# A change to a kernel

A Trainium2 kernel in raw Bass. Each change is traced through the code before it is run; then its result is given, and at the end why.

## The inputs

The reference program's inputs, by name, type and shape:

~~~text
x: float32 [2, 256, 64, 64]
L0_conv_gn_weight: float32 [256]
L0_conv_gn_bias: float32 [256]
L0_conv_qkv_weight: float32 [768, 256]
L0_conv_qkv_bias: float32 [768]
L0_conv_proj_weight: float32 [256, 256]
L0_conv_proj_bias: float32 [256]
L1_conv_gamma0: float32 [256]
L1_conv_beta0: float32 [256]
L1_conv_w0: float32 [256, 256, 3, 3]
L1_conv_gamma1: float32 [256]
L1_conv_beta1: float32 [256]
L1_conv_w1: float32 [256, 256, 3, 3]
~~~

## The kernel

This version passes the check below. Parts that the changes do not touch are left out, as marked.

~~~python
from contextlib import ExitStack
import numpy as np
import concourse.bass as bass
from concourse import mybir
ALU = mybir.AluOpType
ACT = mybir.ActivationFunctionType
F32 = mybir.dt.float32
F16 = mybir.dt.float16
AX = mybir.AxisListType
RMAX = bass.bass_isa.ReduceOp.max
P = 128
B, C, H, W = 2, 256, 64, 64
CB = C // P
HEADS = 4
HD = C // HEADS
GROUPS = 32
N = H * W
TB = 512
NB = N // TB
KT = N // P
QT = TB // P
UNITS = 2 * QT * NB
PBUF = 4
TAPS = 9
PW = W + 2
ROWS = TB // W
EPS = 1e-5
GN_EPS = BN_EPS = EPS
SHIFT = 32768.0
RANGE = 4096.0
GN_MAX = float(np.sqrt(C // GROUPS * N))
BN_MAX = float(np.sqrt(B * N))
GW, GB, QKVB, PB, BN0, BN1 = 0, 2, 4, 10, 12, 16
NPAR = 20
IDENT, GAVG, MASK = 0, P, 2 * P
NCONST = 2 * P + TB
def units_of(kt):
    first = 3 * kt if kt < 8 else 24 + 2 * (kt - 8)
    return range(min(first, UNITS), min(first + (3 if kt < 8 else 2), UNITS))
class Shared:
    pass
def build(nc, x, qkv_t, proj_t, w0_t, w1_t, par_d, const_d, out):
    x1_d = nc.dram_tensor("x1_scratch", (B, CB, P, N), F32, kind="Internal").ap()
    with ExitStack() as top:
        def sem(name):
            return top.enter_context(nc.semaphore(name))
        def sb(stack, name, shape, dt=F32):
            return stack.enter_context(nc.sbuf_tensor(name, shape, dt))
        ps = top.enter_context(nc.psum_tensor("ps", [P, 8, TB], F32))
        ps_s = ps[:, 0:4, :].rearrange("p (s h) n -> p s h n", s=2)
        ps_max = ps[:, 4:6, :]
        ps_o = ps[:, 6, :]
        ps_misc = ps[:, 7, :]
        par = sb(top, "par", [P, NPAR])
        const = sb(top, "const", [P, NCONST])
        signs = [sb(top, f"signs{i}", [P, CB, TAPS, C], F16) for i in range(2)]
        proj_w = sb(top, "proj_w", [P, CB, C])
        ones = sb(top, "ones", [P, P])
        gn_a = sb(top, "gn_a", [P, B * CB])
        gn_b = sb(top, "gn_b", [P, B * CB])
        bound = sb(top, "bound", [P, 4])
        fscale = sb(top, "fscale", [P, 4])
        exp_scale = sb(top, "exp_scale", [P, 1])
        qk_bias = sb(top, "qk_bias", [P, 4])
        proj_bias = sb(top, "proj_bias", [P, CB])
        conv_scale = sb(top, "conv_scale", [P, 2])
        bn_st = sb(top, "bn_st", [P, CB, B * NB, 6])
        xt = sb(top, "xt", [P, 2, CB, TB])
        y32 = sb(top, "y32", [P, 2, 2, TB])
        x_used = sem("x_used")
        x_in = [sem("x_in0"), sem("x_in1")]
        pv_done = sem("pv_done")
        proj_ready = sem("proj_ready")
        conv_evac = sem("conv_evac")
        g = Shared()
        g.ps, g.ps_s, g.ps_max, g.ps_o, g.ps_misc, g.par, g.const = ps, ps_s, ps_max, ps_o, ps_misc, par, const
        g.signs, g.proj_w, g.ones, g.gn_a, g.gn_b, g.bound, g.fscale = signs, proj_w, ones, gn_a, gn_b, bound, fscale
        g.exp_scale, g.qk_bias, g.proj_bias, g.conv_scale, g.bn_st, g.xt, g.y32 = exp_scale, qk_bias, proj_bias, conv_scale, bn_st, xt, y32
        g.x_used, g.x_in, g.pv_done, g.proj_ready, g.conv_evac = x_used, x_in, pv_done, proj_ready, conv_evac
        prologue(nc, x, qkv_t, proj_t, w0_t, w1_t, par_d, const_d, g)
        attention(nc, x, qkv_t, x1_d, g)
        convolutions(nc, x1_d, out, g)
def prologue(nc, x, qkv_t, proj_t, w0_t, w1_t, par_d, const_d, g):
    par, const, ones = g.par, g.const, g.ones
    with ExitStack() as ctx:
        def sem(name):
            return ctx.enter_context(nc.semaphore(name))
        def sb(name, shape, dt=F32):
            return ctx.enter_context(nc.sbuf_tensor(name, shape, dt))
# ... lines 90 to 120 left out
        def _(sp):
            for i in range(B * CB):
                sp.dma_start(xf[:, i, :], x[i // CB, i % CB]).then_inc(xf_in[i], 16)
        @block.scalar
        def _(act):
            act.dma_start(par[:], par_d).then_inc(par_in, 16)
            act.dma_start(const[:], const_d).then_inc(const_in, 16)
            act.dma_start(wq[:].rearrange("p h c j o -> p h (c j o)"),
                          qkv_t.rearrange("h p n -> p h n")).then_inc(wq_in, 16)
            act.dma_start(g.proj_w[:], proj_t.rearrange("c p o -> p c o")).then_inc(proj_in, 16)
            for i, w in enumerate((w0_t, w1_t)):
                act.dma_start(wf[i][:].rearrange("p (c n) -> p c n", c=CB),
                              w.rearrange("c p n -> p c n")).then_inc(w_in[i], 16)
            act.wait_ge(wq_in, 16)
            nc.scalar.activation(wq_abs[:], wq[:], ACT.Abs).then_inc(wq_abs_ready, 1)
            for i in range(2):
                act.wait_ge(w_in[i], 16)
                nc.scalar.activation(g.signs[i][:].rearrange("p c t o -> p (c t o)"), wf[i][:], ACT.Sign)
                if i:
                    act.wait_ge(wsum_ready, 1)
                nc.scalar.activation(wabs[:], wf[i][:], ACT.Abs, accum_out=wsum[:, i:i + 1]).then_inc(wsum_ready, 1)
            act.wait_ge(var_ready, 1)
            nc.scalar.activation(std[:], var[:], ACT.Sqrt).then_inc(std_ready, 1)
        @block.gpsimd
        def _(pool):
            nc.gpsimd.memset(ones[:], 1.0).then_inc(ones_set, 1)
            pool.wait_ge(loc_ready, 1)
            nc.gpsimd.partition_all_reduce(g.bound[:], loc[:], P, RMAX).then_inc(bound_ready, 1)
        @block.tensor
        def _(pe):
            mm = nc.tensor.matmul
            pe.wait_ge(wq_abs_ready, 1)
            pe.wait_ge(xnb_ready, 1)
            for j in range(2):
                for hp in range(2):
                    for c in range(CB):
                        mm(g.ps_misc[:, 2 * j + hp:2 * j + hp + 1], wq_abs[:, hp, c, j, :], xnb[:, c:c + 1],
                           start=(c == 0), stop=(c == CB - 1))
            pe.wait_ge(proj_in, 16)
            for m in range(CB):
                for c in range(CB):
                    last = mm(g.ps_misc[:, 4 + m:5 + m], g.proj_w[:, c, m * P:(m + 1) * P],
                              par[:, QKVB + 4 + c:QKVB + 5 + c], start=(c == 0), stop=(c == CB - 1))
            last.then_inc(small_mm, 1)
            pe.wait_ge(wsum_ready, 2)
            pe.wait_ge(ones_set, 1)
            mm(g.ps[:, 0, 0:2], ones[:], wsum[:], start=True, stop=True).then_inc(wsum_mm, 1)
            pe.wait_ge(const_in, 16)
            pe.wait_ge(mv_ready, 1)
            mm(g.ps[:, 1, 0:2 * B * CB], const[:, GAVG:GAVG + P], mv[:].rearrange("p a b -> p (a b)"),
               start=True, stop=True).then_inc(gmean_mm, 1)
            pe.wait_ge(dev_ready, 1)
            mm(g.ps[:, 2, 0:B * CB], const[:, GAVG:GAVG + P], dev[:], start=True, stop=True).then_inc(gdev_mm, 1)
            pe.sem_inc(g.pv_done, 1)
            pe.sem_inc(g.proj_ready, 4)
        @block.vector
        def _(dve):
# ... lines 178 to 185 left out
            v.scalar_tensor_tensor(out=xnb[:], in0=apar[:, GW:GW + 2], scalar=GN_MAX, in1=apar[:, GB:GB + 2],
                                   op0=ALU.mult, op1=ALU.add).then_inc(xnb_ready, 1)
            bn = apar[:, BN0:BN0 + 8].rearrange("p (l k c) -> p l k c", l=2, k=2)
            step(v.scalar_tensor_tensor(out=cbound[:], in0=bn[:, :, 0, :], scalar=BN_MAX, in1=bn[:, :, 1, :],
# ... lines 190 to 193 left out
            step(v.tensor_reduce(loc[:, 0:2], qkb[:].rearrange("p (j h) -> p j h", j=2), AX.X, ALU.max))
            v.tensor_reduce(loc[:, 2:4], cbound[:], AX.X, ALU.max).then_inc(loc_ready, 1)
            for i in range(B * CB):
                dve.wait_ge(xf_in[i], 16)
# ... lines 198 to 200 left out
                last = v.bn_aggr(mv[:, i, :], gn_st[:, i].rearrange("p n s -> p (n s)"))
            last.then_inc(mv_ready, 1)
            dve.wait_ge(bound_ready, 1)
            step(v.tensor_scalar(g.bound[:], g.bound[:], 1e-6, None, ALU.max))
# ... lines 205 to 215 left out
            step(v.tensor_tensor(tmp[:], mv[:, :, 0], mvg[:, :, 0], ALU.subtract))
            v.tensor_tensor(dev[:], tmp[:], tmp[:], ALU.mult).then_inc(dev_ready, 1)
            dve.wait_ge(gdev_mm, 1)
            v.scalar_tensor_tensor(out=var[:], in0=g.ps[:, 2, 0:B * CB], scalar=GN_EPS, in1=mvg[:, :, 1],
                                   op0=ALU.add, op1=ALU.add).then_inc(var_ready, 1)
            dve.wait_ge(std_ready, 1)
            step(v.reciprocal(var[:], std[:]))
# ... lines 223 to 228 left out
def attention(nc, x, qkv_t, x1_d, g):
    xt, y32 = g.xt, g.y32
    ident = g.const[:, IDENT:IDENT + P]
    mask = g.const[0:QT, MASK:MASK + TB].rearrange("p (a n) -> p a n", a=QT)
    with ExitStack() as ctx:
        def sem(name):
            return ctx.enter_context(nc.semaphore(name))
        def sb(name, shape, dt=F32):
            return ctx.enter_context(nc.sbuf_tensor(name, shape, dt))
        k1 = [sb(f"k1{h}", [P, N], F16) for h in "ab"]
        k2 = [sb(f"k2{h}", [P, N], F16) for h in "ab"]
        q1 = [sb(f"q1{h}", [P, N], F16) for h in "ab"]
        q2 = [sb(f"q2{h}", [P, N], F16) for h in "ab"]
        vals = sb("vals", [P, KT, P])
        prob = sb("prob", [P, PBUF, 2 * TB])
        acc_dve = sb("acc_dve", [P, 2 * TB])
        acc_pool = sb("acc_pool", [P, 2 * TB])
        tot = sb("tot", [P, 2 * TB])
        o_raw = sb("o_raw", [P, TB])
        rec = sb("rec", [P, TB])
        o_all = sb("o_all", [P, CB, N])
        xn = sb("xn", [P, 2, CB, TB])
        wst = sb("wst", [P, CB, 3, P])
        pair_bias = sb("pair_bias", [P, 2])
        m_part = sb("m_part", [P, UNITS])
        m_max = sb("m_max", [P, 2 * QT])
        m_neg = sb("m_neg", [P, 2 * QT])
        x1t = sb("x1t", [P, 2, CB, TB])
        own = [slice(0, HD), slice(HD, P)]
        other = [slice(HD, P), slice(0, HD)]
        fixed_rows = sem("fixed_rows")
        w_staged = sem("w_staged")
        xn_ready = sem("xn_ready")
        y_ready = sem("y_ready")
        hi_ready = sem("hi_ready")
        split_done = sem("split_done")
        v_copied = sem("v_copied")
        s_ready = sem("s_ready")
        exp_done = sem("exp_done")
        dve_add, pool_add = sem("dve_add"), sem("pool_add")
        tot_ready = sem("tot_ready")
        sum_ready = sem("sum_ready")
        o_copied = sem("o_copied")
        rec_done = sem("rec_done")
        norm_done = sem("norm_done")
        mx_ready, mx_used = sem("mx_ready"), sem("mx_used")
# ... lines 275 to 283 left out
        block = ctx.enter_context(nc.Block())
        def cols(i, n=TB):
            return bass.ds(i * n, n)
        @block.sync
        def _(sp):
            with sp.Fori(0, B) as b:
                with sp.Fori(0, 2) as hp:
                    sp.wait_ge(g.proj_ready, 4 + (b * 2 + hp) * (3 * NB))
                    sp.dma_start(wst[:].rearrange("p c j o -> p (c j o)"), qkv_t[bass.ds(hp, 1)].rearrange(
                        "h p n -> (h p) n")).then_inc(w_staged, 16)
                    with sp.Fori(0, NB // 2) as n2:
                        for s in range(2):
                            sp.wait_ge(g.x_used, 1 + s + b * 24 + hp * 8 + n2 * 2)
                            sp.dma_start(xt[:, s], x[bass.ds(b, 1), :, :, cols(n2 * 2 + s)].rearrange(
                                "b c p n -> p (b c) n")).then_inc(g.x_in[s], 16)
                with sp.Fori(0, NB // 2) as n2:
                    for s in range(2):
                        sp.wait_ge(g.x_used, 17 + s + b * 24 + n2 * 2)
                        sp.dma_start(xt[:, s], x[bass.ds(b, 1), :, :, cols(n2 * 2 + s)].rearrange(
                            "b c p n -> p (b c) n")).then_inc(g.x_in[s], 16)
                    for s in range(2):
                        sp.wait_ge(x1_ready, (b * NB + n2 * 2 + s + 3) * CB)
                        sp.dma_start(x1_d[bass.ds(b, 1), :, :, cols(n2 * 2 + s)].rearrange("b c p n -> p (b c) n"),
                                     x1t[:, s]).then_inc(x1_out[s], 16)
            for s in range(2):
                sp.wait_ge(x1_out[s], 16 + 16 * B * NB // 2)
        @block.gpsimd
        def _(pool):
            for h in range(2):
                nc.gpsimd.memset(q2[h][other[h], :], 0.0).then_inc(fixed_rows, 1)
                nc.gpsimd.memset(k2[h][other[h], :], 0.0).then_inc(fixed_rows, 1)
            pool.wait_ge(fixed_rows, 4)
            for h in range(2):
                s0 = other[h].start
                nc.gpsimd.memset(k2[h][s0:s0 + QT, :], SHIFT).then_inc(fixed_rows, 1)
            def sums(it):
                for j in range(1, KT // 2):
                    pool.wait_ge(exp_done, it * KT + (2 * j + 1))
                    if j == 1:
                        pool.wait_ge(tot_ready, it + 1)
                    else:
                        pool.wait_ge(pool_add, it * 15 + (j - 1))
                    a = prob[:, 0] if j == 1 else acc_pool[:]
                    nc.gpsimd.tensor_tensor(acc_pool[:], a, prob[:, 2 * j % PBUF], ALU.add).then_inc(pool_add, 1)
                pool.wait_ge(pool_add, it * 15 + 15)
                pool.wait_ge(dve_add, it * 15 + 15)
                nc.gpsimd.tensor_tensor(tot[:], acc_pool[:], acc_dve[:], ALU.add).then_inc(tot_ready, 1)
            pool.sem_inc(tot_ready, 1)
            with pool.Fori(0, B * 2) as pair:
                with pool.Fori(0, NB) as qb:
                    sums(pair * NB + qb)
        @block.scalar
        def _(act):
            def project(b, hp, n2, s):
                pn = (b * 2 + hp) * NB + n2 * 2 + s
                for j, dst in enumerate((q1, k1)):
                    act.wait_ge(g.proj_ready, 4 + pn * 3 + j + 1)
                    act.wait_ge(split_done, 8 + pn * 8)
                    nc.scalar.activation(y32[:, s, j], g.ps_s[:, s, j], ACT.Identity,
                                         bias=pair_bias[:, j:j + 1],
                                         scale=g.fscale[:, j:j + 1]).then_inc(y_ready, 1)
                    act.wait_ge(y_ready, pn * 2 + (j + 1))
                    for h in range(2):
                        last = nc.scalar.activation(dst[h][own[h], cols(n2 * 2 + s)], y32[own[h], s, j], ACT.Copy)
                    last.then_inc(hi_ready, 1)
            def softmax(it, first):
                for kt in range(KT):
                    act.wait_ge(s_ready, it * KT + (kt + 1))
                    if kt >= PBUF or not first:
                        act.wait_ge(g.pv_done, 1 + it * KT + (kt - PBUF + 1))
                        act.wait_ge(dve_add if kt % 2 else pool_add,
                                    it * 15 + (max((kt - PBUF) // 2, 1) if kt >= PBUF else kt // 2 - 1))
                    nc.scalar.activation(prob[:, kt % PBUF], g.ps_s[:, kt % 2].rearrange("p h n -> p (h n)"),
                                         ACT.Exp, scale=g.exp_scale[:]).then_inc(exp_done, 1)
                act.wait_ge(g.pv_done, 1 + it * KT + KT)
                if not first:
                    act.wait_ge(norm_done, it)
                nc.scalar.activation(o_raw[:], g.ps_o, ACT.Copy).then_inc(o_copied, 1)
            act.sem_inc(split_done, 16)
            with act.Fori(0, B) as b:
                with act.Fori(0, 2) as hp:
                    it0 = (b * 2 + hp) * NB
                    for j in range(2):
                        last = nc.scalar.activation(pair_bias[:, j:j + 1], g.qk_bias[:, bass.ds(hp + 2 * j, 1)], ACT.Copy)
                    last.then_inc(bias_ready, 1)
                    act.wait_ge(bias_ready, b * 2 + hp + 1)
                    act.wait_ge(g.pv_done, 1 + it0 * KT)
                    with act.Fori(0, NB // 2) as n2:
                        for s in range(2):
# ... lines 373 to 377 left out
        def _(pe):
            mm = nc.tensor.matmul
            def project(b, hp, n2, s):
                pn = (b * 2 + hp) * NB + n2 * 2 + s
                pe.wait_ge(w_staged, 16 * (b * 2 + hp + 1))
                pe.wait_ge(xn_ready, (pn + 1) * CB)
                pe.wait_ge(split_done, 8 + pn * 8)
                for j in range(2):
                    for c in range(CB):
                        last = mm(g.ps_s[:, s, j], wst[:, c, j, :], xn[:, s, c, :], start=(c == 0), stop=(c == CB - 1))
                    last.then_inc(g.proj_ready, 1)
                pe.wait_ge(v_copied, 1 + pn)
                for t in range(QT):
                    for c in range(CB):
                        last = mm(g.ps_max[:, s, t * P:(t + 1) * P], xn[:, s, c, t * P:(t + 1) * P], wst[:, c, 2, :],
                                  start=(c == 0), stop=(c == CB - 1))
                last.then_inc(g.proj_ready, 1)
            def max_unit(it, qb, u):
                h, t, kb = u // (QT * NB), u // NB % QT, u % NB
                if u >= 2:
                    pe.wait_ge(mx_used, it * UNITS + (u - 1))
                mm(g.ps_max[:, u % 2], q1[h][:, bass.ds(qb * TB + t * P, P)], k1[h][:, kb * TB:(kb + 1) * TB],
                   start=True, stop=True).then_inc(mx_ready, 1)
            def max_rows(it):
                pe.wait_ge(m_neg_ready, it + 1)
                for h in range(2):
                    last = mm(g.ps_misc[0:QT, h * P:(h + 1) * P], m_neg[:, h * QT:(h + 1) * QT], ident,
                              start=True, stop=True)
                last.then_inc(m_rows, 1)
            def column_sums(it):
                pe.wait_ge(tot_ready, it + 2)
                for h in range(2):
                    last = mm(g.ps_misc[own[h], :], g.ones[:, 0:HD], tot[:, h * TB:(h + 1) * TB], start=True, stop=True)
                last.then_inc(sum_ready, 1)
            def values(it, kt, first):
                pe.wait_ge(exp_done, it * KT + (kt + 1))
                if kt == 0 and not first:
                    pe.wait_ge(o_copied, it)
                for h in range(2):
                    last = mm(g.ps_o[own[h], :], vals[:, kt, own[h]], prob[:, kt % PBUF, h * TB:(h + 1) * TB],
                              start=(kt == 0), stop=(kt == KT - 1))
                last.then_inc(g.pv_done, 1)
            def query_block(it, qb, first, with_max):
                pe.wait_ge(q2_ready, (it + 1) * 2)
                for kt in range(KT):
                    if kt >= 2 or not first:
                        pe.wait_ge(exp_done, it * KT + (kt - 1))
                    keys = slice(kt * P, (kt + 1) * P)
                    for h in range(2):
                        mm(g.ps_s[:, kt % 2, h], k1[h][:, keys], q1[h][:, cols(qb)], start=True, stop=False)
                        last = mm(g.ps_s[:, kt % 2, h], k2[h][:, keys], q2[h][:, cols(qb)], start=False, stop=True)
                    last.then_inc(s_ready, 1)
                    if with_max:
                        for u in units_of(kt):
                            max_unit(it + 1, qb + 1, u)
                    if kt:
                        values(it, kt - 1, first)
                    if kt == 5 and not first:
                        column_sums(it - 1)
                    if kt == 29 and with_max:
                        if not first:
                            pe.wait_ge(norm_done, it)
                        max_rows(it + 1)
                values(it, KT - 1, first)
            with pe.Fori(0, B) as b:
                with pe.Fori(0, 2) as hp:
                    it0 = (b * 2 + hp) * NB
                    with pe.Fori(0, NB // 2) as n2:
                        for s in range(2):
                            project(b, hp, n2, s)
                    pe.wait_ge(split_done, 16 + (it0 + NB) * 8)
                    pe.wait_ge(v_copied, 2 + it0 + NB)
                    pe.wait_ge(fixed_rows, 6)
                    for u in range(UNITS):
                        max_unit(it0, 0, u)
                    max_rows(it0)
                    query_block(it0, 0, True, True)
                    with pe.Fori(1, NB - 1) as qb:
                        query_block(it0 + qb, qb, False, True)
                    query_block(it0 + (NB - 1), NB - 1, False, False)
                    pe.wait_ge(norm_done, it0 + (NB - 1))
                    column_sums(it0 + (NB - 1))
                with pe.Fori(0, NB // 2) as n2:
                    for s in range(2):
                        pe.wait_ge(norm_done, (b + 1) * (2 * NB))
                        pe.wait_ge(x1_ready, (b * NB + n2 * 2 + s + 1) * CB)
                        for m in range(CB):
                            for c in range(CB):
                                last = mm(g.ps_s[:, s, m], g.proj_w[:, c, m * P:(m + 1) * P],
                                          o_all[:, c, cols(n2 * 2 + s)], start=(c == 0), stop=(c == CB - 1))
                        last.then_inc(out_ready, 1)
        @block.vector
        def _(dve):
# ... lines 471 to 474 left out
            for s in range(2):
                dve.sem_inc(x1_out[s], 16)
            def project(b, hp, n2, s):
                pn = (b * 2 + hp) * NB + n2 * 2 + s
                dve.wait_ge(g.x_in[s], 16 * (b * 12 + hp * 4 + n2 + 1))
                dve.wait_ge(g.proj_ready, 1 + pn * 3)
                for c in range(CB):
                    i = bass.ds(b * CB + c, 1)
                    v.tensor_scalar(xn[:, s, c], xt[:, s, c], g.gn_a[:, i], g.gn_b[:, i],
                                    ALU.mult, ALU.add).then_inc(xn_ready, 1)
                dve.wait_ge(xn_ready, (pn + 1) * CB)
                dve.sem_inc(g.x_used, 1)
            def split(b, hp, n2, s):
                pn = (b * 2 + hp) * NB + n2 * 2 + s
                here = cols(n2 * 2 + s)
                dve.wait_ge(g.pv_done, 1 + (b * 2 + hp) * (NB * KT))
                dve.wait_ge(hi_ready, pn * 2 + 1)
                for h in range(2):
                    v.tensor_tensor(q2[h][own[h], here], y32[own[h], s, 0], q1[h][own[h], here],
                                    ALU.subtract).then_inc(split_done, 1)
                    v.tensor_copy(q1[h][other[h], here], q1[h][own[h], here]).then_inc(split_done, 1)
                dve.wait_ge(hi_ready, pn * 2 + 2)
                for h in range(2):
                    v.tensor_tensor(k1[h][other[h], here], y32[own[h], s, 1], k1[h][own[h], here],
                                    ALU.subtract).then_inc(split_done, 1)
                    v.tensor_copy(k2[h][own[h], here], k1[h][own[h], here]).then_inc(split_done, 1)
                dve.wait_ge(g.proj_ready, 4 + (pn + 1) * 3)
                v.tensor_copy(vals[:, bass.ds((n2 * 2 + s) * QT, QT), :],
                              g.ps_max[:, s].rearrange("p (t d) -> p t d", t=QT)).then_inc(v_copied, 1)
            def max_unit(it, u):
                dve.wait_ge(mx_ready, it * UNITS + (u + 1))
                v.tensor_reduce(m_part[:, u:u + 1], g.ps_max[:, u % 2], AX.X, ALU.max).then_inc(mx_used, 1)
            def negate_max(it):
                dve.wait_ge(mx_used, it * UNITS + UNITS)
                v.tensor_reduce(m_max[:], m_part[:].rearrange("p (t k) -> p t k", k=NB), AX.X,
                                ALU.max).then_inc(m_max_done, 1)
                dve.wait_ge(m_max_done, it + 1)
                v.tensor_scalar(m_neg[:], m_max[:], -1.0 / SHIFT, None, ALU.mult).then_inc(m_neg_ready, 1)
            def write_max_rows(it, qb):
                dve.wait_ge(m_rows, it + 1)
                for h in range(2):
                    s0 = other[h].start
                    v.tensor_tensor(q2[h][s0:s0 + QT, cols(qb)].rearrange("p (a n) -> p a n", a=QT),
                                    g.ps_misc[0:QT, h * P:(h + 1) * P].unsqueeze(1).to_broadcast([QT, QT, P]),
                                    mask, ALU.mult).then_inc(q2_ready, 1)
            def normalize(it, hp, qb):
                dve.wait_ge(sum_ready, it + 1)
                dve.wait_ge(o_copied, it + 1)
                v.reciprocal(rec[:], g.ps_misc).then_inc(rec_done, 1)
                dve.wait_ge(rec_done, it + 1)
                v.tensor_tensor(o_all[:, bass.ds(hp, 1), cols(qb)].rearrange("p a n -> p (a n)"), o_raw[:], rec[:],
                                ALU.mult).then_inc(norm_done, 1)
            def query_block(it, hp, qb, first, with_max):
                for kt in range(KT + 1):
                    if with_max and kt < KT:
                        for u in units_of(kt):
                            max_unit(it + 1, u)
                    j = (kt - 2) // 2
                    if kt % 2 == 0 and j >= 1:
                        dve.wait_ge(exp_done, it * KT + kt)
                        if j == 1:
                            dve.wait_ge(tot_ready, it + 1)
                        if j > 1:
                            dve.wait_ge(dve_add, it * 15 + (j - 1))
                        a = prob[:, 1] if j == 1 else g_acc[:]
                        v.tensor_tensor(g_acc[:], a, prob[:, (kt - 1) % PBUF], ALU.add).then_inc(dve_add, 1)
                    if kt == 6 and not first:
                        normalize(it - 1, hp, qb - 1)
                    if kt == 27 and with_max:
                        negate_max(it + 1)
                    if kt == 29 and with_max:
                        write_max_rows(it + 1, qb + 1)
            g_acc = acc_dve
            with dve.Fori(0, B) as b:
                with dve.Fori(0, 2) as hp:
                    it0 = (b * 2 + hp) * NB
                    with dve.Fori(0, NB // 2) as n2:
                        for s in range(2):
                            project(b, hp, n2, s)
                        for s in range(2):
                            split(b, hp, n2, s)
                    for u in range(UNITS):
                        max_unit(it0, u)
                    negate_max(it0)
                    dve.wait_ge(fixed_rows, 6)
                    write_max_rows(it0, 0)
                    query_block(it0, hp, 0, True, True)
                    with dve.Fori(1, NB - 1) as qb:
                        query_block(it0 + qb, hp, qb, False, True)
                    query_block(it0 + (NB - 1), hp, NB - 1, False, False)
                    normalize(it0 + (NB - 1), hp, NB - 1)
                with dve.Fori(0, NB // 2) as n2:
                    for s in range(2):
                        nn = b * NB + n2 * 2 + s
# ... lines 569 to 572 left out
                        for m in range(CB):
                            v.scalar_tensor_tensor(out=x1t[:, s, m], in0=g.ps_s[:, s, m],
                                                   scalar=g.proj_bias[:, m:m + 1], in1=xt[:, s, m],
                                                   op0=ALU.add, op1=ALU.add).then_inc(x1_ready, 1)
                        dve.wait_ge(x1_ready, (nn + 3) * CB)
                        for m in range(CB):
# ... lines 579 to 581 left out
def convolutions(nc, x1_d, out, g):
    xt, y32 = g.xt, g.y32
    X0 = B * 3 * NB
    with ExitStack() as ctx:
        def sem(name):
            return ctx.enter_context(nc.semaphore(name))
        def sb(name, shape, dt=F32):
            return ctx.enter_context(nc.sbuf_tensor(name, shape, dt))
# ... lines 590 to 609 left out
        block = ctx.enter_context(nc.Block())
        def cols(n):
            return bass.ds(n * TB, TB)
        @block.sync
        def _(sp):
            def load(l, b, n2, s):
                xl = X0 + (l * B + b) * NB + n2 * 2 + s
                sp.wait_ge(g.x_used, 1 + xl)
                sp.dma_start(xt[:, s], x1_d[bass.ds(b, 1), :, :, cols(n2 * 2 + s)].rearrange(
                    "b c p n -> p (b c) n")).then_inc(g.x_in[s], 16)
            with sp.Fori(0, B) as b:
                with sp.Fori(0, NB // 2) as n2:
                    for s in range(2):
                        load(0, b, n2, s)
            with sp.Fori(0, B) as b:
                with sp.Fori(0, NB // 2) as n2:
                    for s in range(2):
                        load(1, b, n2, s)
                    for s in range(2):
                        sp.wait_ge(ot_ready, (b * NB + n2 * 2 + s + 1) * CB)
                        sp.dma_start(out[bass.ds(b, 1), :, :, cols(n2 * 2 + s)].rearrange("b c p n -> p (b c) n"),
                                     ot[:, s]).then_inc(out_done[s], 16)
            for s in range(2):
                sp.wait_ge(out_done[s], 16 + 16 * B * NB // 2)
        @block.gpsimd
        def _(pool):
            for a in (a_hi, a_lo):
                for c in range(CB):
                    nc.gpsimd.memset(a[:, c, :, 0, :], 0.0).then_inc(border, 1)
                    nc.gpsimd.memset(a[:, c, :, PW - 1, :], 0.0).then_inc(border, 1)
                    nc.gpsimd.memset(a[:, c, :, 1:PW - 1, 0], 0.0).then_inc(border, 1)
                    nc.gpsimd.memset(a[:, c, :, 1:PW - 1, PW - 1], 0.0).then_inc(border, 1)
        @block.scalar
        def _(act):
# ... lines 644 to 678 left out
        def _(pe):
            def conv(l, b, n, last_rows):
                t = (l * B + b) * NB + n
                pe.wait_ge(lo_done, 2 + t + (1 if last_rows else 2))
                for m in range(CB):
                    pe.wait_ge(g.conv_evac, t * CB + m + 1)
                    k = 0
                    for c in range(CB):
                        for tap in range(TAPS):
                            for a in (a_hi, a_lo):
                                rows = bass.ds(n * ROWS + tap // 3, ROWS)
                                last = nc.tensor.matmul(
                                    g.ps[:, m, :], g.signs[l][:, c, tap, m * P:(m + 1) * P],
                                    a[:, c, bass.ds(b, 1), rows, tap % 3:tap % 3 + W].rearrange("p b r w -> p (b r) w"),
                                    start=(k == 0), stop=(k == CB * TAPS * 2 - 1))
                                k += 1
                    last.then_inc(conv_ready, 1)
            pe.sem_inc(g.conv_evac, 2)
            pe.wait_ge(border, 8 * CB)
            for l in range(2):
                with pe.Fori(0, B) as b:
                    with pe.Fori(0, NB - 1) as n:
                        conv(l, b, n, False)
                    conv(l, b, NB - 1, True)
        @block.vector
        def _(dve):
# ... lines 705 to 710 left out
            def batch_norm(l):
                par, col = g.par, (BN0, BN1)[l]
                for m in range(CB):
                    step(v.bn_aggr(bmv[:, m, :], g.bn_st[:, m].rearrange("p n s -> p (n s)")))
                v.tensor_scalar(bvar[:], bmv[:, :, 1], BN_EPS, None, ALU.add).then_inc(bvar_ready, 1)
                dve.wait_ge(bstd_ready, l + 1)
                step(v.reciprocal(brs[:], bstd[:]))
# ... lines 718 to 720 left out
                step(v.tensor_tensor(btmp[:], par[:, col + 2:col + 4], brs[:], ALU.subtract))
                v.tensor_scalar(bn_b[:, l, :], btmp[:], g.fscale[:, 2 + l:3 + l], None, ALU.mult).then_inc(bn_ready, 1)
            def split(l, b, n2, s):
                t = (l * B + b) * NB + n2 * 2 + s
                dve.wait_ge(relu_done, (t + 1) * CB)
                for c in range(CB):
                    hi, lo = (a[:, c, bass.ds(b, 1), bass.ds((n2 * 2 + s) * ROWS + 1, ROWS), 1:W + 1].rearrange(
                        "p b r w -> p (b r) w") for a in (a_hi, a_lo))
                    y = y32[:, s, c].rearrange("p (r w) -> p r w", r=ROWS)
                    v.tensor_copy(hi, y).then_inc(hi_done, 1)
                    dve.wait_ge(hi_done, t * CB + (c + 1))
                    last = v.tensor_tensor(lo, y, hi, ALU.subtract)
                last.then_inc(lo_done, 1)
            def stats(b, n):
                for m in range(CB):
                    dve.wait_ge(g.conv_evac, 2 + (b * NB + n) * CB + (m + 1))
                    v.bn_stats(g.bn_st[:, m, bass.ds(b * NB + n, 1), :].rearrange("p a s -> p (a s)"),
                               hid[:, m, bass.ds(b, 1), cols(n)].rearrange("p b n -> p (b n)")).then_inc(hid_stats, 1)
            def finish(b, n2, s):
                t = b * NB + n2 * 2 + s
                dve.wait_ge(g.x_in[s], 16 * ((X0 + B * NB) // 2 + b * (NB // 2) + n2 + 1))
                dve.wait_ge(out_done[s], 16 * (b * (NB // 2) + n2 + 1))
                for m in range(CB):
                    dve.wait_ge(conv_ready, (B * NB + t) * CB + (m + 1))
                    v.scalar_tensor_tensor(out=ot[:, s, m], in0=g.ps[:, m, :], scalar=g.conv_scale[:, 1:2],
                                           in1=xt[:, s, m], op0=ALU.mult, op1=ALU.add).then_inc(ot_ready, 1)
                    dve.wait_ge(ot_ready, t * CB + (m + 1))
                    dve.sem_inc(g.conv_evac, 1)
# ... lines 749 to 780 left out
def kernel(**inputs):
# ... lines 782 to 796 left out
    args = [nc.dram_tensor(f"in_{k}", v.shape, F32, kind="ExternalInput").ap() for k, v in arrays.items()]
    args.append(nc.dram_tensor("out_y", (B, CB, P, N), F32, kind="ExternalOutput").ap())
# ... lines 799 to 802 left out
~~~

## The check

Each version is built for the chip and then run in the instruction-level simulator with its race detector on. The run must end, and the outputs must be finite and agree with the reference within bounds. A version can fail by a data race, a semaphore race, a deadlock, NaN or inf, wrong values, a read of memory that it has not written, or a refusal by the build. The simulator fills memory that was never written with NaN and refuses most reads of bytes that still belong to an earlier tile.

## Change 1, to the kernel above

~~~diff
--- before.py
+++ after.py
@@ -34,9 +34,17 @@
 NPAR = 20
 IDENT, GAVG, MASK = 0, P, 2 * P
 NCONST = 2 * P + TB
+DVE_TILES = [kt for kt in range(KT) if kt % 4 == 3]
+POOL_TILES = [kt for kt in range(KT) if kt % 4 != 3]
+DVE_ADDS, POOL_ADDS = len(DVE_TILES) - 1, len(POOL_TILES) - 1
+SPLITS = 6
 def units_of(kt):
     first = 3 * kt if kt < 8 else 24 + 2 * (kt - 8)
-    return range(min(first, UNITS), min(first + (3 if kt < 8 else 2), UNITS))
+    u = [n for n in range(first, first + (3 if kt < 8 else 2)) if n < UNITS]
+    return (u[:1], [], u[1:]) if len(u) < 3 else (u[:1], u[1:2], u[2:])
+def adds_until(kt):
+    tiles = DVE_TILES if kt in DVE_TILES else POOL_TILES
+    return max(tiles.index(kt), 1)
 class Shared:
     pass
 def build(nc, x, qkv_t, proj_t, w0_t, w1_t, par_d, const_d, out):
@@ -254,6 +262,7 @@
         m_max = sb("m_max", [P, 2 * QT])
         m_neg = sb("m_neg", [P, 2 * QT])
         x1t = sb("x1t", [P, 2, CB, TB])
+        ps_v = [g.ps_o, g.ps_misc]
         own = [slice(0, HD), slice(HD, P)]
         other = [slice(HD, P), slice(0, HD)]
         fixed_rows = sem("fixed_rows")
@@ -262,6 +271,7 @@
         y_ready = sem("y_ready")
         hi_ready = sem("hi_ready")
         split_done = sem("split_done")
+        qlo_done = sem("qlo_done")
         v_copied = sem("v_copied")
         s_ready = sem("s_ready")
         exp_done = sem("exp_done")
@@ -316,33 +326,48 @@
             for h in range(2):
                 s0 = other[h].start
                 nc.gpsimd.memset(k2[h][s0:s0 + QT, :], SHIFT).then_inc(fixed_rows, 1)
+            def split(b, hp, n2, s):
+                pn = (b * 2 + hp) * NB + n2 * 2 + s
+                pool.wait_ge(g.pv_done, 1 + (b * 2 + hp) * (NB * KT))
+                pool.wait_ge(hi_ready, pn * 2 + 1)
+                for h in range(2):
+                    nc.gpsimd.tensor_tensor(q2[h][own[h], cols(n2 * 2 + s)], y32[own[h], s, 0],
+                                            q1[h][own[h], cols(n2 * 2 + s)], ALU.subtract).then_inc(qlo_done, 1)
             def sums(it):
-                for j in range(1, KT // 2):
-                    pool.wait_ge(exp_done, it * KT + (2 * j + 1))
-                    if j == 1:
+                for n in range(1, POOL_ADDS + 1):
+                    pool.wait_ge(exp_done, it * KT + (POOL_TILES[n] + 1))
+                    if n == 1:
                         pool.wait_ge(tot_ready, it + 1)
                     else:
-                        pool.wait_ge(pool_add, it * 15 + (j - 1))
-                    a = prob[:, 0] if j == 1 else acc_pool[:]
-                    nc.gpsimd.tensor_tensor(acc_pool[:], a, prob[:, 2 * j % PBUF], ALU.add).then_inc(pool_add, 1)
-                pool.wait_ge(pool_add, it * 15 + 15)
-                pool.wait_ge(dve_add, it * 15 + 15)
+                        pool.wait_ge(pool_add, it * POOL_ADDS + (n - 1))
+                    a = prob[:, POOL_TILES[0] % PBUF] if n == 1 else acc_pool[:]
+                    nc.gpsimd.tensor_tensor(acc_pool[:], a, prob[:, POOL_TILES[n] % PBUF], ALU.add).then_inc(pool_add, 1)
+                pool.wait_ge(pool_add, (it + 1) * POOL_ADDS)
+                pool.wait_ge(dve_add, (it + 1) * DVE_ADDS)
                 nc.gpsimd.tensor_tensor(tot[:], acc_pool[:], acc_dve[:], ALU.add).then_inc(tot_ready, 1)
             pool.sem_inc(tot_ready, 1)
-            with pool.Fori(0, B * 2) as pair:
-                with pool.Fori(0, NB) as qb:
-                    sums(pair * NB + qb)
+            pool.sem_inc(qlo_done, 4)
+            with pool.Fori(0, B) as b:
+                with pool.Fori(0, 2) as hp:
+                    with pool.Fori(0, NB // 2) as n2:
+                        for s in range(2):
+                            split(b, hp, n2, s)
+                    with pool.Fori(0, NB) as qb:
+                        sums((b * 2 + hp) * NB + qb)
         @block.scalar
         def _(act):
             def project(b, hp, n2, s):
                 pn = (b * 2 + hp) * NB + n2 * 2 + s
                 for j, dst in enumerate((q1, k1)):
                     act.wait_ge(g.proj_ready, 4 + pn * 3 + j + 1)
-                    act.wait_ge(split_done, 8 + pn * 8)
+                    if j:
+                        act.wait_ge(split_done, SPLITS * (pn + 1))
+                    else:
+                        act.wait_ge(qlo_done, 2 + 2 * pn)
                     nc.scalar.activation(y32[:, s, j], g.ps_s[:, s, j], ACT.Identity,
                                          bias=pair_bias[:, j:j + 1],
                                          scale=g.fscale[:, j:j + 1]).then_inc(y_ready, 1)
-                    act.wait_ge(y_ready, pn * 2 + (j + 1))
+                    act.wait_ge(y_ready, 4 + pn * 2 + (j + 1))
                     for h in range(2):
                         last = nc.scalar.activation(dst[h][own[h], cols(n2 * 2 + s)], y32[own[h], s, j], ACT.Copy)
                     last.then_inc(hi_ready, 1)
@@ -351,15 +376,17 @@
                     act.wait_ge(s_ready, it * KT + (kt + 1))
                     if kt >= PBUF or not first:
                         act.wait_ge(g.pv_done, 1 + it * KT + (kt - PBUF + 1))
-                        act.wait_ge(dve_add if kt % 2 else pool_add,
-                                    it * 15 + (max((kt - PBUF) // 2, 1) if kt >= PBUF else kt // 2 - 1))
+                        last = (kt - PBUF) % KT
+                        adder, adds = (dve_add, DVE_ADDS) if last in DVE_TILES else (pool_add, POOL_ADDS)
+                        act.wait_ge(adder, it * adds + (adds_until(last) if kt >= PBUF else adds_until(last) - adds))
                     nc.scalar.activation(prob[:, kt % PBUF], g.ps_s[:, kt % 2].rearrange("p h n -> p (h n)"),
                                          ACT.Exp, scale=g.exp_scale[:]).then_inc(exp_done, 1)
                 act.wait_ge(g.pv_done, 1 + it * KT + KT)
                 if not first:
-                    act.wait_ge(norm_done, it)
+                    act.wait_ge(norm_done, it * QT)
                 nc.scalar.activation(o_raw[:], g.ps_o, ACT.Copy).then_inc(o_copied, 1)
-            act.sem_inc(split_done, 16)
+            act.sem_inc(split_done, 2 * SPLITS)
+            act.sem_inc(y_ready, 4)
             with act.Fori(0, B) as b:
                 with act.Fori(0, 2) as hp:
                     it0 = (b * 2 + hp) * NB
@@ -381,7 +408,7 @@
                 pn = (b * 2 + hp) * NB + n2 * 2 + s
                 pe.wait_ge(w_staged, 16 * (b * 2 + hp + 1))
                 pe.wait_ge(xn_ready, (pn + 1) * CB)
-                pe.wait_ge(split_done, 8 + pn * 8)
+                pe.wait_ge(y_ready, 2 + pn * 2)
                 for j in range(2):
                     for c in range(CB):
                         last = mm(g.ps_s[:, s, j], wst[:, c, j, :], xn[:, s, c, :], start=(c == 0), stop=(c == CB - 1))
@@ -389,15 +416,25 @@
                 pe.wait_ge(v_copied, 1 + pn)
                 for t in range(QT):
                     for c in range(CB):
-                        last = mm(g.ps_max[:, s, t * P:(t + 1) * P], xn[:, s, c, t * P:(t + 1) * P], wst[:, c, 2, :],
+                        last = mm(ps_v[s][:, t * P:(t + 1) * P], xn[:, s, c, t * P:(t + 1) * P], wst[:, c, 2, :],
                                   start=(c == 0), stop=(c == CB - 1))
                 last.then_inc(g.proj_ready, 1)
-            def max_unit(it, qb, u):
-                h, t, kb = u // (QT * NB), u // NB % QT, u % NB
-                if u >= 2:
-                    pe.wait_ge(mx_used, it * UNITS + (u - 1))
-                mm(g.ps_max[:, u % 2], q1[h][:, bass.ds(qb * TB + t * P, P)], k1[h][:, kb * TB:(kb + 1) * TB],
-                   start=True, stop=True).then_inc(mx_ready, 1)
+            def first_maxima(it, n2, s, first=False):
+                pe.wait_ge(split_done, SPLITS * (it + n2 * 2 + s + 3))
+                for h in range(2):
+                    for t in range(QT):
+                        n = h * QT + t
+                        if not (first and n < 2):
+                            pe.wait_ge(mx_used, it * UNITS + (n2 * 2 + s) * (2 * QT) + (n - 1))
+                        mm(g.ps_max[:, n % 2], q1[h][:, t * P:(t + 1) * P], k1[h][:, cols(n2 * 2 + s)],
+                           start=True, stop=True).then_inc(mx_ready, 1)
+            def next_maxima(it, qb, units):
+                for u in units:
+                    h, t, kb = u // (QT * NB), u // NB % QT, u % NB
+                    if u >= 2:
+                        pe.wait_ge(mx_used, it * UNITS + (u - 1))
+                    mm(g.ps_max[:, u % 2], q1[h][:, bass.ds(qb * TB + t * P, P)], k1[h][:, kb * TB:(kb + 1) * TB],
+                       start=True, stop=True).then_inc(mx_ready, 1)
             def max_rows(it):
                 pe.wait_ge(m_neg_ready, it + 1)
                 for h in range(2):
@@ -424,42 +461,49 @@
                         pe.wait_ge(exp_done, it * KT + (kt - 1))
                     keys = slice(kt * P, (kt + 1) * P)
                     for h in range(2):
+                        if h and with_max:
+                            next_maxima(it + 1, qb + 1, units_of(kt)[0])
                         mm(g.ps_s[:, kt % 2, h], k1[h][:, keys], q1[h][:, cols(qb)], start=True, stop=False)
                         last = mm(g.ps_s[:, kt % 2, h], k2[h][:, keys], q2[h][:, cols(qb)], start=False, stop=True)
                     last.then_inc(s_ready, 1)
                     if with_max:
-                        for u in units_of(kt):
-                            max_unit(it + 1, qb + 1, u)
+                        next_maxima(it + 1, qb + 1, units_of(kt)[1])
                     if kt:
                         values(it, kt - 1, first)
+                    if with_max:
+                        next_maxima(it + 1, qb + 1, units_of(kt)[2])
                     if kt == 5 and not first:
                         column_sums(it - 1)
                     if kt == 29 and with_max:
                         if not first:
-                            pe.wait_ge(norm_done, it)
+                            pe.wait_ge(norm_done, it * QT)
                         max_rows(it + 1)
                 values(it, KT - 1, first)
             with pe.Fori(0, B) as b:
                 with pe.Fori(0, 2) as hp:
                     it0 = (b * 2 + hp) * NB
-                    with pe.Fori(0, NB // 2) as n2:
-                        for s in range(2):
-                            project(b, hp, n2, s)
-                    pe.wait_ge(split_done, 16 + (it0 + NB) * 8)
+                    project(b, hp, 0, 0)
+                    project(b, hp, 0, 1)
+                    first_maxima(it0, 0, 0, True)
+                    with pe.Fori(1, NB // 2) as n2:
+                        project(b, hp, n2, 0)
+                        first_maxima(it0, n2 - 1, 1)
+                        project(b, hp, n2, 1)
+                        first_maxima(it0, n2, 0)
+                    first_maxima(it0, NB // 2 - 1, 1)
+                    pe.wait_ge(qlo_done, 4 + 2 * (it0 + NB))
                     pe.wait_ge(v_copied, 2 + it0 + NB)
                     pe.wait_ge(fixed_rows, 6)
-                    for u in range(UNITS):
-                        max_unit(it0, 0, u)
                     max_rows(it0)
                     query_block(it0, 0, True, True)
                     with pe.Fori(1, NB - 1) as qb:
                         query_block(it0 + qb, qb, False, True)
                     query_block(it0 + (NB - 1), NB - 1, False, False)
-                    pe.wait_ge(norm_done, it0 + (NB - 1))
+                    pe.wait_ge(norm_done, (it0 + (NB - 1)) * QT)
                     column_sums(it0 + (NB - 1))
                 with pe.Fori(0, NB // 2) as n2:
                     for s in range(2):
-                        pe.wait_ge(norm_done, (b + 1) * (2 * NB))
+                        pe.wait_ge(norm_done, (b + 1) * (2 * NB * QT))
                         pe.wait_ge(x1_ready, (b * NB + n2 * 2 + s + 1) * CB)
                         for m in range(CB):
                             for c in range(CB):
@@ -490,8 +534,6 @@
                 dve.wait_ge(g.pv_done, 1 + (b * 2 + hp) * (NB * KT))
                 dve.wait_ge(hi_ready, pn * 2 + 1)
                 for h in range(2):
-                    v.tensor_tensor(q2[h][own[h], here], y32[own[h], s, 0], q1[h][own[h], here],
-                                    ALU.subtract).then_inc(split_done, 1)
                     v.tensor_copy(q1[h][other[h], here], q1[h][own[h], here]).then_inc(split_done, 1)
                 dve.wait_ge(hi_ready, pn * 2 + 2)
                 for h in range(2):
@@ -500,10 +542,16 @@
                     v.tensor_copy(k2[h][own[h], here], k1[h][own[h], here]).then_inc(split_done, 1)
                 dve.wait_ge(g.proj_ready, 4 + (pn + 1) * 3)
                 v.tensor_copy(vals[:, bass.ds((n2 * 2 + s) * QT, QT), :],
-                              g.ps_max[:, s].rearrange("p (t d) -> p t d", t=QT)).then_inc(v_copied, 1)
-            def max_unit(it, u):
-                dve.wait_ge(mx_ready, it * UNITS + (u + 1))
-                v.tensor_reduce(m_part[:, u:u + 1], g.ps_max[:, u % 2], AX.X, ALU.max).then_inc(mx_used, 1)
+                              ps_v[s].rearrange("p (t d) -> p t d", t=QT)).then_inc(v_copied, 1)
+            def first_maxima(it, n2, s):
+                for n in range(2 * QT):
+                    dve.wait_ge(mx_ready, it * UNITS + (n2 * 2 + s) * (2 * QT) + (n + 1))
+                    v.tensor_reduce(m_part[:, bass.ds(n2 * 2 + (n * NB + s), 1)], g.ps_max[:, n % 2], AX.X,
+                                    ALU.max).then_inc(mx_used, 1)
+            def next_maxima(it, units):
+                for u in units:
+                    dve.wait_ge(mx_ready, it * UNITS + (u + 1))
+                    v.tensor_reduce(m_part[:, u:u + 1], g.ps_max[:, u % 2], AX.X, ALU.max).then_inc(mx_used, 1)
             def negate_max(it):
                 dve.wait_ge(mx_used, it * UNITS + UNITS)
                 v.tensor_reduce(m_max[:], m_part[:].rearrange("p (t k) -> p t k", k=NB), AX.X,
@@ -517,44 +565,59 @@
                     v.tensor_tensor(q2[h][s0:s0 + QT, cols(qb)].rearrange("p (a n) -> p a n", a=QT),
                                     g.ps_misc[0:QT, h * P:(h + 1) * P].unsqueeze(1).to_broadcast([QT, QT, P]),
                                     mask, ALU.mult).then_inc(q2_ready, 1)
-            def normalize(it, hp, qb):
-                dve.wait_ge(sum_ready, it + 1)
-                dve.wait_ge(o_copied, it + 1)
-                v.reciprocal(rec[:], g.ps_misc).then_inc(rec_done, 1)
-                dve.wait_ge(rec_done, it + 1)
-                v.tensor_tensor(o_all[:, bass.ds(hp, 1), cols(qb)].rearrange("p a n -> p (a n)"), o_raw[:], rec[:],
-                                ALU.mult).then_inc(norm_done, 1)
+            def normalize(it, hp, qb, parts):
+                for n in parts:
+                    c = slice(n * P, (n + 1) * P)
+                    if n == 0:
+                        dve.wait_ge(sum_ready, it + 1)
+                        dve.wait_ge(o_copied, it + 1)
+                    v.reciprocal(rec[:, c], g.ps_misc[:, c]).then_inc(rec_done, 1)
+                    dve.wait_ge(rec_done, it * QT + (n + 1))
+                    v.tensor_tensor(o_all[:, bass.ds(hp, 1), bass.ds(qb * TB + n * P, P)].rearrange("p a n -> p (a n)"),
+                                    o_raw[:, c], rec[:, c], ALU.mult).then_inc(norm_done, 1)
             def query_block(it, hp, qb, first, with_max):
+                adds = 0
                 for kt in range(KT + 1):
                     if with_max and kt < KT:
-                        for u in units_of(kt):
-                            max_unit(it + 1, u)
-                    j = (kt - 2) // 2
-                    if kt % 2 == 0 and j >= 1:
+                        for units in units_of(kt):
+                            next_maxima(it + 1, units)
+                    if kt - 1 in DVE_TILES[1:]:
                         dve.wait_ge(exp_done, it * KT + kt)
-                        if j == 1:
+                        if adds == 0:
                             dve.wait_ge(tot_ready, it + 1)
-                        if j > 1:
-                            dve.wait_ge(dve_add, it * 15 + (j - 1))
-                        a = prob[:, 1] if j == 1 else g_acc[:]
-                        v.tensor_tensor(g_acc[:], a, prob[:, (kt - 1) % PBUF], ALU.add).then_inc(dve_add, 1)
-                    if kt == 6 and not first:
-                        normalize(it - 1, hp, qb - 1)
+                        else:
+                            dve.wait_ge(dve_add, it * DVE_ADDS + adds)
+                        a = prob[:, DVE_TILES[0] % PBUF] if adds == 0 else acc_dve[:]
+                        v.tensor_tensor(acc_dve[:], a, prob[:, (kt - 1) % PBUF], ALU.add).then_inc(dve_add, 1)
+                        adds += 1
+                    if kt in range(6, 6 + 2 * QT, 2) and not first:
+                        normalize(it - 1, hp, qb - 1, [(kt - 6) // 2])
                     if kt == 27 and with_max:
                         negate_max(it + 1)
                     if kt == 29 and with_max:
                         write_max_rows(it + 1, qb + 1)
-            g_acc = acc_dve
             with dve.Fori(0, B) as b:
                 with dve.Fori(0, 2) as hp:
                     it0 = (b * 2 + hp) * NB
-                    with dve.Fori(0, NB // 2) as n2:
-                        for s in range(2):
-                            project(b, hp, n2, s)
-                        for s in range(2):
-                            split(b, hp, n2, s)
-                    for u in range(UNITS):
-                        max_unit(it0, u)
+                    project(b, hp, 0, 0)
+                    project(b, hp, 0, 1)
+                    split(b, hp, 0, 0)
+                    project(b, hp, 1, 0)
+                    with dve.Fori(0, NB // 2 - 2) as n2:
+                        split(b, hp, n2, 1)
+                        first_maxima(it0, n2, 0)
+                        project(b, hp, n2 + 1, 1)
+                        split(b, hp, n2 + 1, 0)
+                        first_maxima(it0, n2, 1)
+                        project(b, hp, n2 + 2, 0)
+                    split(b, hp, NB // 2 - 2, 1)
+                    first_maxima(it0, NB // 2 - 2, 0)
+                    project(b, hp, NB // 2 - 1, 1)
+                    split(b, hp, NB // 2 - 1, 0)
+                    first_maxima(it0, NB // 2 - 2, 1)
+                    split(b, hp, NB // 2 - 1, 1)
+                    first_maxima(it0, NB // 2 - 1, 0)
+                    first_maxima(it0, NB // 2 - 1, 1)
                     negate_max(it0)
                     dve.wait_ge(fixed_rows, 6)
                     write_max_rows(it0, 0)
@@ -562,7 +625,7 @@
                     with dve.Fori(1, NB - 1) as qb:
                         query_block(it0 + qb, hp, qb, False, True)
                     query_block(it0 + (NB - 1), hp, NB - 1, False, False)
-                    normalize(it0 + (NB - 1), hp, NB - 1)
+                    normalize(it0 + (NB - 1), hp, NB - 1, range(QT))
                 with dve.Fori(0, NB // 2) as n2:
                     for s in range(2):
                         nn = b * NB + n2 * 2 + s
~~~

### Trace

1. Hunks in order.
- Constants: `DVE_TILES` (3,7,...,31: 8 tiles), `POOL_TILES` (24 tiles), so `DVE_ADDS`=7 and `POOL_ADDS`=23; `SPLITS`=6. `units_of` now returns three lists, and `adds_until` is new.
- `ps_v` = banks 6 and 7 for value projections; new semaphore `qlo_done`.
- GpSimd: `split` writes q2 low parts; `sums` is redistributed.
- ScalarE: the y32 waits change, `y_ready` is primed by 4, the prob-slot waits change, and `norm_done` is scaled by QT=4.
- TensorE: `project` waits on `y_ready`; `first_maxima` interleaves with `project`; maxima are spread within `query_block`.
- VectorE: `split` loses the q2 subtract; `first_maxima` is added; `normalize` runs in four parts; the projection loop is software-pipelined.

2. `units_of`. For kt<8, `first`=3kt gives three units, `(u[:1],u[1:2],u[2:])`. For kt=8..27, `first`=24+2(kt-8) gives two, ending at 63. For kt≥28 the lists are empty. UNITS=2·4·8=64, and TensorE issues units in rising order, as VectorE consumes them. All 64 precede `negate_max` at kt==27 on VectorE and `max_rows` at kt==29 on TensorE. Closed.

3. Probability slots. PBUF=4, so tile kt sits in slot kt%4, and slot 3 always belongs to the VectorE adder. For kt=4, `last`=0 and `adds_until(0)`=max(0,1)=1: Pool add 1 reads tiles 0 and 1. For kt=5, last=1 and index 1 gives 1. For kt=6, index 2 gives 2. For kt=7, last=3 is DVE index 0, so 1. That add reads tiles 3 and 7, but tile 7 is the tile being written. Both occupy slot 3, since PBUF=4.

4. Does that stop the kernel? The VectorE lines are `if kt - 1 in DVE_TILES[1:]: dve.wait_ge(exp_done, it * KT + kt)` and `a = prob[:, DVE_TILES[0] % PBUF] if adds == 0 else acc_dve[:]`, adding `prob[:, (kt - 1) % PBUF]`. At it=0 the first add is at kt=8. It waits `exp_done`≥8, meaning tiles 0..7 are exponentiated. Before writing tile 7, ScalarE waits `dve_add`≥0·7+1=1. `dve_add` reaches 1 only after that first add. ScalarE holds `exp_done` at 7 and VectorE needs 8: a cycle.

5. Could PBUF be changed in a place that would break this? `PBUF = 4` is shown as context before the first hunk and no hunk alters it. `prob = sb("prob", [P, PBUF, 2 * TB])` is unchanged too. Even without the wait, `a` and the other operand would both be slot 3, so tile 3 would be lost. The passing code avoided this with neighbouring tiles 1 and 3 in different slots.

6. Is `dve_add` raised anywhere else? The printed increments are only the `.then_inc(dve_add, 1)` in `query_block`. VectorE's opening lines are partly left out, and the printed priming lines there are `x1_out`. In the old code the wait before tile 5 was `dve_add`≥`max((5-4)//2,1)`=1, met by the add of tiles 1 and 3, so the old protocol started from zero. The old `sums` likewise waited for exactly `it*15+15`, with no offset. The diff adds no `sem_inc(dve_add`. The cycle stands.

7. Does execution get that far? Pool priming: `qlo_done` starts at 4. ScalarE j=0 waits 2+2pn: pn=0 needs 2, and pn=2 needs 6, which is pn=0's two subtracts beyond the 4. So each y32 slot is released by the split two projections earlier. For j=1, `split_done` needs 6(pn+1): 12 primed covers pn=0 and 1, and pn=2 needs 18, which is pn=0's six VectorE operations (two q1 copies, then four k operations). TensorE `project` waits `y_ready`≥2+2pn: with 4 primed, pn=1 needs 4 and pn=2 needs 6, pn=0's two activations. Consistent.

8. Projection order. TensorE issues p0, p1, maxima for block 0, then p2, maxima 1, p3, maxima 2, up to p7, maxima 6, maxima 7. VectorE issues project 0, 1, split 0, project 2, then for n2=0: split 1, maxima 0, project 3, split 2, maxima 1, project 4.
- TensorE maxima 0 waits `split_done`≥6·3=18, which split 0 raises.
- TensorE p2 needs xn from VectorE project 2 (issued before split 1) and `v_copied`≥3, whose third count is split 1's or split 0's copy according to the left-out priming. The wait in `pe.wait_ge(v_copied, 2 + it0 + NB)` implies a priming of 2, so p2 needs split 0's copy.
- VectorE maxima 0 consumes `mx_ready` 1..8, issued on TensorE before p2. VectorE split 1 needs p1's value counts, also earlier on TensorE.
- TensorE p3 needs VectorE project 3, issued after maxima 0. VectorE split 2 needs p2, already issued.
The tail runs split 5, maxima 4, project 7, split 6, maxima 5, split 7, maxima 6, maxima 7, matching. No cycle.

9. The maxima waits. `first` skips n=0 and 1; n=2 waits `mx_used`≥it·64+1, and later blocks wait (block·8)+(n-1). Block 1, n=0 waits 7, so the previous user of bank 4, the seventh unit, is freed. Each block has eight units and the banks alternate, so this is right. The m_part column is n·8+block, inside 64.

10. Bank 7. p1, p3, ... put values in `ps_misc`, and `max_rows` follows `v_copied`≥2+it0+NB, so all copies are out. At a later pair, `ps_misc` may still hold the previous pair's sums while `normalize` reads them, but VectorE's copy for the new pair comes after normalize on its own queue, and TensorE's p0 needs xn from VectorE `project`, issued after `normalize`; p1 likewise. The Trainium skill warns that only a completion signal orders engines, so this remains a lesser question. It is reached only after the first pair.

11. Back in the first pair, query block 0, TensorE supplies scores: tile kt needs `exp_done`≥kt-1, so scores for 7 are issued after tile 5. `values` for tiles 0..6 proceed. Pool's adds run on tiles 0, 1, 2, 4, 5, 6, so ScalarE's waits for tiles 4, 5 and 6 close (tile 6 needs Pool add 2 on tile 2). VectorE passes its maxima through kt=7, but it also takes `units_of(8)` at kt=8 before the add. TensorE at kt=8 needs `exp_done`≥7, which holds, so units 24 and, after `values(7)`, unit 25 are due; `values(7)` waits `exp_done`≥8 and stalls. VectorE may therefore stop first on unit 25's `mx_ready`. Either way it lies before the first `dve_add` increment, and everything depends on tile 7's exponential.

12. Ranking: the missing first add is certain on every schedule, in iteration 0, before any output is written. ScalarE waits for `dve_add`≥1 before tile 7, and VectorE cannot issue that add until tile 7 is done. The ordering question of step 10 would come later. A deadlock is forecast.

Verdict before the run: it deadlocks (chance of passing: 3 in 100).

### Result

The version deadlocked.

~~~text
DeadlockException: Deadlock detected!
simulate(): machine quiescent with 15 timeline(s) still parked — deadlock:
  Core 0: DVE waits for PE, PE waits for ACT, ACT waits for DVE.
  The program has branches, so an instruction said to be still to come may never run.
  Core 0: DVE is stuck at I-4038 (TensorReduce, kernel.py:554): mx_ready (Sem148) is 89 and must be >= 90. PE I-1381 (Matmult, kernel.py:429) adds 1 on each pass of its loop, and PE is stuck in that loop at I-1797; 159 more instructions would add to it.
  Core 0: PE is stuck at I-1797 (Matmult, kernel.py:454): exp_done (Sem140) is 7 and must be >= 8. ACT I-789 (Activation, kernel.py:382) adds 1 on each pass of its loop, and ACT is stuck in that loop at I-835; 63 more instructions would add to it.
  Core 0: ACT is stuck at I-835 (Activation, kernel.py:382): dve_add (Sem141) is 0 and must be >= 1. DVE I-4045 (TensorTensor, kernel.py:591) would add 1, but comes 3 instructions after I-4038, where DVE is stuck; 20 more instructions would add to it.
  Core 0: PL is stuck at I-508 (RegisterAlu, just before kernel.py:344): exp_done (Sem140) is 7 and must be >= 9. ACT I-789 (Activ
~~~

## Trying a fix

Steps 3 and 4 found it: ACT, stuck at I-835 with `dve_add` 0, needs VectorE's first add, which needs tile 7; `exp_done` stays 7. `DVE_TILES` must open with two tiles in different slots, so tile 1 moves there and `POOL_TILES` loses it.

~~~diff
--- before.py
+++ after.py
@@ -35,6 +35,6 @@
 IDENT, GAVG, MASK = 0, P, 2 * P
 NCONST = 2 * P + TB
-DVE_TILES = [kt for kt in range(KT) if kt % 4 == 3]
-POOL_TILES = [kt for kt in range(KT) if kt % 4 != 3]
+DVE_TILES = [kt for kt in range(KT) if kt % 4 == 3 or kt == 1]
+POOL_TILES = [kt for kt in range(KT) if kt not in DVE_TILES]
 DVE_ADDS, POOL_ADDS = len(DVE_TILES) - 1, len(POOL_TILES) - 1
 SPLITS = 6
~~~

VectorE's first add now takes tiles 1 and 3 from slots 1 and 3 after `exp_done` 4, before tiles 5 and 7 need it. GpSimd starts with tiles 0 and 2. The counts become 8 and 22, and every printed wait derives from them. No buffer grows. The remaining risk is a race or a miscount in later iterations or the later pair, which the deadlock hid; the printed counts agree, so a pass is likelier. Chance of passing: 82 in 100.

The patched version passed the check.

The pass confirms the new tile lists; the patched version was not run on a chip. The patch cures the fault and adds no extra order, but GpSimd gives tile 1 up to VectorE, which makes 8 adds instead of 7. "`DVE_TILES` must open with two tiles in different slots" is too strong: copying tile 3 into `acc_dve` after `exp_done` ≥ 4 would also free slot 3. No run tested the other hunks alone.

## Why change 1 failed

The deciding rule comes from code and message: a wait cannot be met by an instruction that itself waits, directly or through other engines, for what that wait holds back. Before the change, the first VectorE add took tiles 1 and 3, from two slots. A chip would hang too (not run); the Trainium skill's page on debugging hangs lists unsatisfiable semaphore waits as a cause.

The trace in hindsight. Steps 3 and 4 decided it, and step 11 foresaw VectorE stopping on unit 25.

Step 6 left VectorE's partly left-out opening lines open; `dve_add` at 0 settles that nothing primed it. Step 8 inferred the `v_copied` priming of 2 from a wait; the runs passing the first projections agree with it.

Step 10 left the bank 7 reuse open. The code closes it: `normalize` waits on `rec_done` after every reciprocal, before VectorE issues the next pair's `project`, whose `xn_ready` gates TensorE. The patched version keeps those lines and passed.

To carry over. When work on a ring of buffers is redistributed, check that two tiles read by one instruction never share a slot (index modulo the ring size), and that the wait freeing a slot does not depend on an instruction that needs that slot's next contents.
